# A change to a kernel

A Trainium2 kernel in raw Bass. Each change is traced through the code before it is run; then its result is given, and at the end why.

## The inputs

From the reference program:

~~~python
kernel_name = 'mk_prb_d1_jaxref_r8_9037d1'
_drawn_inputs = setup_inputs
def setup_inputs(seed: int=0):
    np.random.seed(seed)
    _w = jnp.asarray
    def _L0_attn_setup():
        import jax, jax.numpy as jnp
        import numpy as np
        EMBED_DIM = 128
        NUM_HEADS = 16
        HEAD_DIM = EMBED_DIM // NUM_HEADS
        BATCH = 2
        SEQ = 256
        NEG_INF = float('-inf')
        key = jax.random.key(seed)
        k1, k2, k3, k4, k5 = jax.random.split(key, 5)
        return {'query': jax.random.normal(k1, (BATCH, SEQ, EMBED_DIM), dtype=jnp.float32), 'key': jax.random.normal(k2, (BATCH, SEQ, EMBED_DIM), dtype=jnp.float32), 'value': jax.random.normal(k3, (BATCH, SEQ, EMBED_DIM), dtype=jnp.float32), 'in_proj_weight': jax.random.normal(k4, (3 * EMBED_DIM, EMBED_DIM), dtype=jnp.float32) * (1.0 / np.sqrt(EMBED_DIM)), 'out_proj_weight': jax.random.normal(k5, (EMBED_DIM, EMBED_DIM), dtype=jnp.float32) * (1.0 / np.sqrt(EMBED_DIM))}
    _L0_attn_in = _L0_attn_setup()
    def _L0_ffn_setup():
        import jax, jax.numpy as jnp
        import numpy as np
        H, I, E_ROUTED, TOP_K = (128, 352, 7, 2)
        B, S = (4, 256)
        def _expert(h, g, u, d):
            return jnp.einsum('...i,hi->...h', jax.nn.silu(h @ g.T) * (h @ u.T), d)
        key = jax.random.key(seed)
        ks = jax.random.split(key, 10)
        sc = 0.02
        return {'x': jax.random.normal(ks[0], (B, S, H), dtype=jnp.float32), 'sg': jax.random.normal(ks[1], (I, H), dtype=jnp.float32) * sc, 'su': jax.random.normal(ks[2], (I, H), dtype=jnp.float32) * sc, 'sd': jax.random.normal(ks[3], (H, I), dtype=jnp.float32) * sc, 'rg': jax.random.normal(ks[4], (E_ROUTED, I, H), dtype=jnp.float32) * sc, 'ru': jax.random.normal(ks[5], (E_ROUTED, I, H), dtype=jnp.float32) * sc, 'rd': jax.random.normal(ks[6], (E_ROUTED, H, I), dtype=jnp.float32) * sc, 'wr': jax.random.normal(ks[7], (E_ROUTED, H), dtype=jnp.float32) * sc, 'rb': jnp.zeros((E_ROUTED,), dtype=jnp.float32)}
    _L0_ffn_in = _L0_ffn_setup()
    _d = {'L0_attn_query': _L0_attn_in['query'], 'L0_attn_key': _L0_attn_in['key'], 'L0_attn_value': _L0_attn_in['value'], 'L0_attn_in_proj_weight': _L0_attn_in['in_proj_weight'], 'L0_attn_out_proj_weight': _L0_attn_in['out_proj_weight'], 'L0_ffn_sg': _L0_ffn_in['sg'], 'L0_ffn_su': _L0_ffn_in['su'], 'L0_ffn_sd': _L0_ffn_in['sd'], 'L0_ffn_rg': _L0_ffn_in['rg'], 'L0_ffn_ru': _L0_ffn_in['ru'], 'L0_ffn_rd': _L0_ffn_in['rd'], 'L0_ffn_wr': _L0_ffn_in['wr'], 'L0_ffn_rb': _L0_ffn_in['rb']}
    _x0 = _d['L0_attn_query']
    _d['L0_attn_query'] = jax.random.normal(jax.random.fold_in(jax.random.key(seed), 1), (16, 256, 128), dtype=_x0.dtype)
    del _x0
    return _d
def setup_inputs(seed=0):
    import zlib
    import numpy as np
    out = dict(_drawn_inputs(seed))
    spreads = {'L0_ffn_rb': (0.0, 0.8)}
    factors = {'L0_ffn_sg': 5.812,
     'L0_ffn_su': 5.644,
     'L0_ffn_sd': 5.678,
     'L0_ffn_rg': 8.0,
     'L0_ffn_ru': 8.0,
     'L0_ffn_rd': 8.0,
     'L0_ffn_wr': 8.0}
    for name, (base, spread) in spreads.items():
        noise = np.random.default_rng([zlib.crc32(name.encode()), seed]).standard_normal(out[name].shape)
        drawn = base * np.exp(spread * noise) if base else spread * noise
        out[name] = jnp.asarray(drawn.astype(out[name].dtype))
    for name, factor in factors.items():
        out[name] = (out[name] * factor).astype(out[name].dtype)
    return out
~~~

## The kernel

This version passes the check below. Parts that the changes do not touch are left out, as marked.

~~~python
from contextlib import ExitStack
import numpy as np
import concourse.bass as bass
from concourse import mybir
F32 = mybir.dt.float32
F32R = mybir.dt.float32r
BF16 = mybir.dt.bfloat16
I32 = mybir.dt.int32
U32 = mybir.dt.uint32
ALU = mybir.AluOpType
ACT = mybir.ActivationFunctionType
AX = mybir.AxisListType
NB, SEQ, EMB = 16, 256, 128
# ... lines 14 to 16 left out
TILES = NB * SEQ // 128
EXPERTS, INNER = 8, 352
ROUTED, TOPK = EXPERTS - 1, 2
TS = 512
# ... lines 21 to 24 left out
NR = NF + NH
NSH = NB * SEQ // TS
NT = NR + NSH
SUB = TS // 128
MT = 3
LIST = UNITS * HS
WHOLE = [r for r in range(NR) if r % 3 != 2 and r != NR - 1]
HALVES = [r for r in range(NR) if r not in WHOLE]
assert len(WHOLE) == NF and len(HALVES) == NH > ROUTED
def subs(r):
    return SUB if r in WHOLE else SUB // 2
def start(r):
    return TS * WHOLE.index(r) if r in WHOLE else TS * NF + HS * HALVES.index(r)
def scattered(r, ring):
    return sum(16 * subs(k) for k in range(r % ring, r + 1, ring))
EARLY = 2
def routed(i):
    return i - EARLY if EARLY <= i < EARLY + NR else None
def shared(i):
    return None if routed(i) is not None else i if i < EARLY else i - NR
def place(c):
    return c if c < EARLY else c + NR
def columns(i):
# ... lines 48 to 58 stand in the diff
    i, m = divmod(u, MT)
    if m == 2 and i - 1 in (EARLY + NR - 1, NT - 1):
        return i - 1
    if m == (1 - turning(i) if i < NT else 0) and i >= 2 and i - 2 not in (EARLY + NR - 1, NT - 1):
        return i - 2
    return None
def attention_parts(c):
    if c < 2:
        return None, 0
    if c < 4:
        return c - 2, MT * (place(c - 2) + 1)
    if c < 6:
        return None, MT * place(c - 4) + 1
    return c - 4, MT * (place(c - 4) + 1)
PARTS = {EARLY + r: EARLY + k for k, r in enumerate((12, 13, 15, 16))}
PARTS.update({place(4): 6, place(5): 7})
RESULT, ADDED, _n = {}, {}, 0
for _u in range(NT * MT + 3):
    if finished(_u) is not None and shared(finished(_u)) is not None:
        _n += 1
        RESULT[shared(finished(_u))] = _n
# ... lines 80 to 82 left out
def updated(c):
    return max(ADDED[c, k] for k in range(TOPK))
def before(c, n):
    return max([0] + [m for m in (RESULT[c], *(ADDED[c, k] for k in range(TOPK))) if m < n])
WB = 3 * 128
# ... lines 88 to 91 left out
GROUP = 4
NG = TILES // GROUP
NK = 6
ROW = EMB + 2
NXG, NYS, NYG = 7, 4, 4
# ... lines 97 to 101 left out
C_ID, C_MASK, C_LT, C_ONE, C_THR, C_IDX, C_TRI = 0, 128, 256, 384, 388, 404, 404 + 2 * NR
# ... lines 103 to 105 left out
S_IN, S_V, S_R, S_OUT, S_ALL = 0, 256, 384, 392, 520
HEAD = 384
PAIRS = ((0, 1), (2, 3))
def constants():
# ... lines 110 to 122 left out
    c[:, C_ROW:C_ROW + TILES] = t // SUB * TS + SUB * p[:, None] + t % SUB
# ... lines 124 to 133 left out
def build(nc, x_d, small_d, rb_d, w_d, const_d, out_d):
    with ExitStack() as ctx:
# ... lines 136 to 139 left out
        x_sb = sb("x_sb", [128, TILES, 128])
# ... lines 141 to 152 left out
        ident = const[:, C_ID:C_ID + 128]
        wd = nc.dram_tensor("wd", (EXPERTS * 128, 2 * WC), F32).ap()
        xs_d = nc.dram_tensor("xs", (LIST, ROW), F32).ap()
        ys_d = nc.dram_tensor("ys", (TOPK * NB * SEQ, EMB), F32).ap()
        qk_d = nc.dram_tensor("qk", (4 * HEADS * 32, 512), F32).ap()
        work = sb("work", [128, 5120])
        ring = sb("ring", [128, 5120], F32R)
        P = [work[:, 1536 * k:1536 * k + 1536] for k in range(2)]
# ... lines 161 to 186 left out
        ones = o_all[:, 1024:1024 + SUB * ROW]
# ... lines 188 to 199 left out
        xg = [xn_flat[:, SUB * ROW * k:SUB * ROW * (k + 1)].rearrange("p (j e) -> p j e", j=SUB) for k in range(NXG)]
        v_flat = v_all[:, :, :].rearrange("p t e -> p (t e)")
        yst = [v_flat[:, 512 * k:512 * k + 512] for k in range(NYS)]
        s_b = [v_flat[:, 2048 + 512 * k:2560 + 512 * k] for k in range(2)]
        hf = [v_flat[:, 3072 + 512 * k:3584 + 512 * k] for k in range(2)]
        ysb = [work[:, 4096 + 512 * k:4608 + 512 * k] for k in range(2)]
        yg = [[work[:, 1024 * a + 512 * k:1024 * a + 512 * k + 512].rearrange("p (j e) -> p j e", j=SUB)
               for k in range(TOPK)] for a in range(NYG)]
        fr = [ring[:, 512 * k:512 * k + 512] for k in range(10)]
        hh, hl = [qk_h[0], qk_l[0]], fr[4:6]
        xth, xtl = fr[1:3], [fr[3], fr[6]]
        def attention(c):
            k = attention_parts(c)[0]
            if k is None:
                return (fr[7], fr[9]) if c % 2 == 0 else (fr[8], fr[0])
            return xh_all[:, k * TS:(k + 1) * TS], xl_all[:, k * TS:(k + 1) * TS]
        ids = xn_all[:, :, EMB].bitcast(U32)
        gains = xn_all[:, :, EMB + 1]
        ps = ctx.enter_context(nc.psum_tensor("ps", [128, 8, 512], F32))
        S = [ps[:, h, 0:HEAD] for h in range(4)]
        T = [ps[:, 4 + h % 2, 0:HEAD] for h in range(4)]
        J, X = ps[:, 6, :], ps[:, 7, :]
        negm = ps[:, PAIRS[1][1], HEAD:HEAD + 8].rearrange("p (h t) -> p h t", t=2)
        TX = [ps[:, 4 + k, 0:256] for k in range(3)]
        VB = [ps[:, 4 + k, 0:272] for k in range(3)]
        G, U, Y = [ps[:, k, :] for k in (0, 1)], [ps[:, k, :] for k in (2, 3)], [ps[:, k, :] for k in (4, 5)]
        XT, YT = ps[:, 6, :], ps[:, 7, :]
        def ub(u):
            return Y[1] if u == 2 else U[u % 2]
# ... lines 229 to 235 left out
        names = ("pq pk hq hk lq lk S max0 max1 mhi mx Mt q4b ST ex sel PV OT T xc rc nm busy "
                 "xn xp xT xh xl V va lg tT oT wcp wlo wzg wsp rs var0 var rt rx selb id0 id1 cnts cnt pos tabs "
                 "split stz pad kzero kone mexp0 ones1 onesb vz v1 "
                 "G U s mul hh hl dn Yc YT yo xgT xth xtl oh ol ob out")
# ... lines 240 to 252 left out
        out_v = out_d.rearrange("b (s p) e -> p (b s) e", p=128)
# ... lines 254 to 281 left out
        def _(sp):
            for k in range(NG):
                part = slice(GROUP * k, GROUP * k + GROUP)
                sp.dma_start(x_sb[:, part, :], x_v[:, part, :]).then_inc(s_in[k], 16)
                if k == 0:
                    sp.dma_start(const[:, :], const_d).then_inc(s_cst, 16)
                    sp.dma_start(small[:, :], small_d).then_inc(s_sml, 16)
            sp.dma_start(rb[:, :], rb_d.partition_broadcast(128)).then_inc(s_rb, 16)
            def load_expert(e):
                if e >= 2:
                    sp.wait_ge(s["wsp"], e - 1)
                else:
                    sp.wait_ge(s["stz"], e + 1)
                whole, parts, _ = expert_loads(e)
                sp.dma_start(blocks[e % 2][:, 0:2, :, :], w_v[:, whole:whole + 2, :, :]).then_inc(s_wld[e % 2], 16)
                for t, a, z in parts:
                    sp.dma_start(blocks[e % 2][:, 2, 0:2, a:z], w_v[:, t, 0:2, a:z]).then_inc(s_wld[e % 2], 16)
                    sp.dma_start(blocks[e % 2][a:z, 2, 2, :], w_v[a:z, t, 2, :]).then_inc(s_wld[e % 2], 16)
            def store_expert(e):
                sp.wait_ge(s["wsp"], e + 1)
                sp.dma_start(wd[128 * e:128 * e + 128, :], wb[e % 3][:, :].bitcast(F32)).then_inc(s_wd[e % 3], 16)
            def heads_rows(b, r, a, z):
                rows = qk_d[b % 4 * 512:b % 4 * 512 + 512, a:z]
                return rows.rearrange("(g x) c -> g x c", x=32)[:, HD * r:HD * r + HD, :]
            sp.wait_ge(s["kzero"], 1)
            sp.wait_ge(s["kone"], 1)
            for b in range(4):
                sp.dma_start(heads_rows(b, 3, 0, 512), qk_f[:, :]).then_inc(s_one, 16)
            for n in STEPS:
                b, j = quad(n)
                if j == 2 and isb(b + 3):
                    sp.wait_ge(s["lq"], b + 4)
                    sp.wait_ge(s["lk"], b + 4)
                    if isb(b - 1):
                        sp.wait_ge(s["ST"], 8 * b)
                    hi, lo = qk_h[(b + 3) % 2], qk_l[(b + 3) % 2]
                    for r, q, k in ((0, hi, hi), (1, lo, hi), (2, hi, lo)):
                        for a, z, src in ((0, 512, q),) if q is k else ((0, 256, q), (256, 512, k)):
                            sp.dma_start(heads_rows(b + 3, r, a, z),
                                         src[:, a:z].bitcast(F32)).then_inc(s_qd[(b + 3) % 2], 16)
                if isq(n + NK):
                    m = n + NK
                    sp.wait_ge(s_qd[m // 4 % 2], stored(m // 4))
                    if isq(n):
                        sp.wait_ge(s["ST"], 2 * n + 2)
                    else:
                        sp.wait_ge(s_one, 64)
                    row = m // 4 % 4 * 512 + m % 4 * 128
                    sp.dma_start(qk4[m % NK].bitcast(F32), qk_d[row:row + 128, :]).then_inc(s_qk[m % NK], 16)
# ... lines 331 to 334 left out
                if n == -1:
                    sp.wait_ge(s["ones1"], 1)
                for k in range(emptied(n - 1), emptied(n)):
                    rows = xs_d[TS * k:TS * (k + 1), :].rearrange("(p j) e -> p (j e)", j=SUB)
                    sp.dma_start(rows, ones).then_inc(s_zero, 16)
            def load_weights(w):
                if w > NR + 1:
                    return
                if 1 <= w <= NR:
                    e = sp.value_load(etab[0:1, w - 1:w], min_val=0, max_val=ROUTED - 1)
                    rows = bass.ds(e * 128, 128)
                else:
                    rows = slice(ROUTED * 128, EXPERTS * 128)
                for m in range(MT):
                    if w >= 3:
                        sp.wait_ge(s["dn"], MT * (w - 4 + EARLY) + m + 1)
                    cols = slice(2 * WB * m, 2 * WB * (m + 1))
                    sp.dma_start(wb[w % 3][:, cols].bitcast(F32), wd[rows, cols]).then_inc(s_wb[w % 3][m], 16)
            def load_tokens(i):
                if i >= NR:
                    return
                if i >= NXG:
                    k = i - NXG
                    sp.wait_ge(s_ys[k % NYS], scattered(k, NYS))
                rows = xs_d[start(i):start(i) + 128 * subs(i), :].rearrange("(p j) e -> p j e", j=subs(i))
                sp.dma_start(xg[i % NXG][:, 0:subs(i), :], rows).then_inc(s_xg[i % NXG], 16)
            def load_results(c):
                if c >= NSH:
                    return
                if c >= NYG:
                    sp.wait_ge(s["ob"], updated(c - NYG))
                for k in range(TOPK):
                    row = k * NB * SEQ + TS * c
                    sp.dma_start(yg[c % NYG][k], ys_d[row:row + TS, :].rearrange("(p j) e -> p j e", j=SUB))\
                        .then_inc(s_yg[c % NYG], 16)
            sp.wait_ge(s["tabs"], 1)
            for k in range(3):
                sp.wait_ge(s_wd[k], 16 * len(range(k, EXPERTS, 3)))
            for w in range(3):
                load_weights(w)
            for sent_part in s_disp:
                sp.wait_ge(sent_part, TILES // 2 * 16)
            sp.wait_ge(s["lg"], NB)
            for r in range(3):
                load_tokens(r)
            for r in range(NR):
                load_tokens(r + 3)
                load_weights(r + 3)
            for r in range(NR - NYS, NR):
                sp.wait_ge(s_ys[r % NYS], scattered(r, NYS))
            for c in range(NYG):
# ... lines 386 to 394 stand in the diff
            pool.wait_ge(s_cst, 16)
            pool.tensor_copy(qk_f[:, 256:512], const[:, C_ONE:C_ONE + 1].to_broadcast([128, 256])).then_inc(s["kone"], 1)
            for buf in mexp:
                pool.memset(buf[:, :, :].bitcast(F32), 0.0).then_inc(s["mexp0"], 1)
            pool.memset(ones, 1.0).then_inc(s["ones1"], 1)
            for f in range(5, NB, 2):
                pool.wait_ge(s["rs"], f // 2 + 1)
                for t in (2 * f, 2 * f + 1):
                    last = pool.tensor_scalar(xn_all[:, t, 0:EMB], x_sb[:, t, :], mv[:, t, 0:1], rstd[:, t:t + 1],
                                              ALU.subtract, ALU.mult)
                last.then_inc(s["xp"], 1)
            for k, buf in enumerate(v_sb):
                pool.memset(buf, 0.0).then_inc(s["vz"], 1)
                pool.wait_ge(s["vz"], k + 1)
                pool.memset(buf[:, :, :, HD:HD + 1], 1.0).then_inc(s["v1"], 1)
            pool.memset(ones_b[:, :], 1.0).then_inc(s["onesb"], 1)
            def split_block(e, k):
                part, high, low = WB * k, 2 * WB * k, 2 * WB * k + WB
                if k == 0:
# ... lines 414 to 416 left out
                pool.tensor_copy(wb[e % 3][:, high:high + WB], stage[e % 2][:, part:part + WB]).then_inc(s["wcp"], 1)
                pool.wait_ge(s["wcp"], MT * e + k + 1)
                for c in range(0, WB, 128):
                    a, h, z = part + c, high + c, low + c
                    last = pool.tensor_tensor(wb[e % 3][:, z:z + 128], stage[e % 2][:, a:a + 128],
                                              wb[e % 3][:, h:h + 128].bitcast(F32), ALU.subtract)
                last.then_inc(s["wlo"], 1)
# ... lines 424 to 435 left out
            def sends(first, last):
                for m in range(first, last):
# ... lines 438 to 444 left out
            for n in STEPS:
                b, j = quad(n)
                between = max(sent(n - 1), sent(n) - 1)
                if isq(n):
                    for k, pair in enumerate(PAIRS[::-1]):
# ... lines 450 to 459 left out
            def attention_low(c, j):
                high, low = attention(c)
                part = slice(128 * j, 128 * j + 128)
                if j == 0:
                    pool.wait_ge(s["oh"], c + 1)
                last = pool.tensor_tensor(low[:, part], o_all[:, c * TS + 128 * j:c * TS + 128 * j + 128],
                                          high[:, part].bitcast(F32), ALU.subtract)
                if j == SUB - 1:
                    last.then_inc(s["ol"], 1)
            for c in range(EARLY):
                for j in range(SUB):
                    attention_low(c, j)
            for i in range(NR):
                pool.wait_ge(s["yo"], i + 1)
                for j in range(subs(i)):
                    if EARLY + i in PARTS:
                        attention_low(PARTS[EARLY + i], j)
                    row = xg[i % NXG][:, j, EMB:EMB + 1].bitcast(U32)
                    pool.indirect_dma_start(out=ys_d, out_offset=bass.IndirectOffsetOnAxis(ap=row, axis=0),
                                            in_=yst[i % NYS][:, EMB * j:EMB * j + EMB], in_offset=None,
                                            bounds_check=TOPK * NB * SEQ - 1, oob_is_err=False)\
                        .then_inc(s_ys[i % NYS], 16)
            for i in range(EARLY + NR, NT):
                if i in PARTS:
                    for j in range(SUB):
                        attention_low(PARTS[i], j)
        @block.scalar
        def _(act):
# ... lines 488 to 491 left out
            def deviations(k):
                act.wait_ge(s["var"], 2 * k + 2)
                part = slice(GROUP * k, GROUP * k + GROUP)
                act.activation(std[:, part], mv[:, part, 1], ACT.Sqrt, bias=eps[:, 0:1]).then_inc(s_std, 1)
            def values(f):
                act.wait_ge(s["V"], f + 1)
                both = VB[f % 3].rearrange("p (t c) -> p t c", t=2)
                act.activation(v_all[:, 2 * f:2 * f + 2, :], both[:, :, 0:128], ACT.Copy)
                act.activation(logit[:, :, 2 * f:2 * f + 2], both[:, :, 128:136].rearrange("p t e -> p e t"),
                               ACT.Copy).then_inc(s["lg"], 1)
            def queries(m):
                if isq(m):
# ... lines 504 to 506 left out
                    act.activation(q4b[m % 2], J[:, 0:256], ACT.Copy).then_inc(s["q4b"], 1)
            def unscaled(n):
# ... lines 509 to 513 left out
                act.activation(xo[c % 2][:, :, j, :, :], view[:, :, :, 0:HD + 1], ACT.Copy).then_inc(s["xc"], 1)
            def step(n):
# ... lines 516 to 518 left out
                if isq(n):
                    for k, pair in enumerate(PAIRS[::-1]):
# ... lines 521 to 525 left out
                        part = P[n % 2][:, HEAD * pair[0]:HEAD * pair[0] + 2 * HEAD]
                        act.activation(part.rearrange("p (k h q) -> p h k q", h=2, q=128),
# ... lines 528 to 531 left out
                if j in (0, 1) and isb(b + 3):
# ... lines 533 to 535 left out
                    act.activation(qk_h[(b + 3) % 2][:, 256 * j:256 * j + 256], side_out(n), ACT.Copy)\
                        .then_inc(s["hk" if j else "hq"], 1)
                c = turned(n)
                if c is not None:
# ... lines 540 to 544 left out
                    act.activation(o_all[:, c * SEQ:(c + 1) * SEQ], side_out(n), ACT.Copy).then_inc(s["oT"], 1)
                if n in N_COUNT:
                    k = N_COUNT.index(n)
                    act.wait_ge(s["cnts"], k + 1)
                    act.activation(rt_buf[:, 1 - k, 0:ROUTED * TILES], side_out(n)[:, 0:ROUTED * TILES], ACT.Copy)\
                        .then_inc(s["cnt"], 1)
                if isq(n - 1):
# ... lines 552 to 556 left out
                    act.activation(ot[:, :], J[:, 256:512], ACT.Copy).then_inc(s["OT"], 1)
                if n >= 0:
                    queries(n + 2)
                if j == 0 and isb(b):
# ... lines 561 to 564 left out
                    act.activation(v_sb[b % 2][:, :, :, 0:HD],
                                   v_all[:, 2 * b:2 * b + 2, :].rearrange("p s (h d) -> p s h d", h=HEADS), ACT.Copy)\
# ... lines 567 to 570 left out
                if n == NQ - 1:
                    load_table(2, ACT.Silu)
            deviations(0)
            deviations(1)
            def high_tokens(f):
                act.wait_ge(s["xT"], f + 1)
                act.activation(xh_all[:, f * SEQ:(f + 1) * SEQ], TX[f % 3], ACT.Copy).then_inc(s["xh"], 1)
            high_tokens(0)
            for f in range(NB):
                if f + 1 < NB:
                    high_tokens(f + 1)
                if f % 2 and f // 2 + 2 < NG:
                    deviations(f // 2 + 2)
                values(f)
                for n in FRONT.get(f, ()):
                    step(n)
            queries(0)
            load_table(1, ACT.Exp)
            def attention_high(c):
                if c >= EARLY:
                    act.wait_ge(s["dn"], attention_parts(c)[1])
                act.activation(attention(c)[0], o_all[:, c * TS:(c + 1) * TS], ACT.Copy).then_inc(s["oh"], 1)
            for n in range(NQ):
                step(n)
# ... lines 595 to 611 stand in the diff
                    return
                act.wait_ge(s["xgT"], r + 1)
                if r >= 2:
                    act.wait_ge(s["U"], MT * (i - 1))
# ... lines 616 to 626 stand in the diff
                sooner = m == 2 and finished(u) is not None
                if sooner:
                    result(i - 1)
                if u < NT * MT:
                    gate(u)
                if u == 0:
                    step(NQ)
                if u == 2:
                    step(NQ + 1)
                if u == 4:
                    step(NQ + 2)
                if i + 1 < NT and m == turning(i):
                    tokens_high(i + 1)
                if m == 0 and i in PARTS:
                    attention_high(PARTS[i])
                if m == 2 and i >= 1 and not sooner:
                    result(i - 1)
                if u < NT * MT:
                    high(u)
        @block.tensor
        def _(pe):
            def mm3(out, wh, wl, xh_, xl_, start, stop):
                pe.matmul(out, wh, xh_, start=start, stop=False, skip_group_check=True)
                pe.matmul(out, wh, xl_, start=False, stop=False, skip_group_check=True)
                return pe.matmul(out, wl, xh_, start=False, stop=stop, skip_group_check=True)
            def values(f):
# ... lines 653 to 655 left out
                for t in range(2):
                    cols = slice(f * SEQ + 128 * t, f * SEQ + 128 * t + 128)
                    for k, (lh, w) in enumerate(((xh_all, small_h), (xl_all, small_h), (xh_all, small_l))):
                        last = pe.matmul(VB[f % 3][:, 136 * t:136 * t + 136], lh[:, cols], w[:, S_V:S_R + 8],
                                         start=(t == 0 and k == 0), stop=(k == 2), skip_group_check=True)
                last.then_inc(s["V"], 1)
            def bank_read(n):
# ... lines 663 to 667 left out
                if turned(n) is not None:
# ... lines 669 to 671 left out
            def has_side(n):
                b, j = quad(n)
                return j in (0, 1) and isb(b + 3) or turned(n) is not None or n in N_COUNT
            def side(n):
                b, j = quad(n)
                out = side_out(n)
                if j in (0, 1) and isb(b + 3):
# ... lines 679 to 681 left out
                    cols, o = slice((b + 3) * SEQ, (b + 4) * SEQ), S_IN + 128 * j
                    mm3(out, small_h[:, o:o + 128], small_l[:, o:o + 128], xh_all[:, cols], xl_all[:, cols],
                        True, True).then_inc(s["pk" if j else "pq"], 1)
                c = turned(n)
                if c is not None:
                    pe.wait_ge(s["nm"], c + 1)
                    for t in range(2):
                        last = pe.transpose(out[:, 128 * t:128 * t + 128], on[c % 2][:, t, :], ident)
                    last.then_inc(s["tT"], 1)
                if n in N_COUNT:
# ... lines 692 to 694 left out
                    for k, choice in enumerate(chosen):
                        last = pe.matmul(out[:, 0:ROUTED * TILES], counted[:, :], choice, start=(k == 0),
                                         stop=(k == 1), skip_group_check=True)
                    last.then_inc(s["cnts"], 1)
            def rows_of(h):
                return slice(32 * h, 32 * h + 32)
# ... lines 701 to 716 left out
            def scores(n, half):
                m = n + 3
                (a, b), (c, d) = PAIRS[half], PAIRS[1 - half]
                if isq(m):
                    pe.wait_ge(s_qk[m % NK], m // NK * 16 + 16)
                    if m:
                        pe.wait_ge(s[("max0", "mx")[half]], m)
                if isq(n):
                    pe.wait_ge(s["q4b"], n + 1)
                    if n or half:
                        pe.wait_ge(s["ex"], 2 * n + half)
# ... lines 728 to 751 left out
            def sums(n):
# ... lines 753 to 761 left out
                for h in range(4):
                    last = pe.matmul(J[32 * h:32 * h + 32, 384:512], v_sb[b % 2][:, 1, 4 * j + h, :],
                                     p[:, h // 2, h % 2, 0, :], start=False, stop=True,
                                     skip_group_check=True)
                last.then_inc(s["PV"], 1)
            def step(n):
# ... lines 768 to 772 left out
                if isq(n - 2):
# ... lines 774 to 777 left out
                    for t in range(2):
                        last = pe.transpose(X[:, 128 * t:128 * t + 128], ot[:, 128 * t:128 * t + 128], ident)
                    last.then_inc(s["T"], 1)
# ... lines 781 to 791 left out
            def tokens_across(f):
# ... lines 793 to 800 left out
                for t in range(2):
                    last = pe.transpose(TX[f % 3][:, 128 * t:128 * t + 128], xn_all[:, 2 * f + t, 0:EMB], ident)
                last.then_inc(s["xT"], 1)
# ... lines 804 to 821 left out
                    idle(1 if f in FRONT else 3)
                for n in FRONT.get(f, ()):
                    if n == -3:
                        pe.wait_ge(s_prep, N_PREP)
                        pe.wait_ge(s["lq"], 2)
                        pe.wait_ge(s["lk"], 2)
                    step(n)
            pe.wait_ge(s["lg"], NB - 1)
            maxima(0)
            idle(2)
            pe.wait_ge(s["lg"], NB)
            def weights(u, k):
                a = 2 * WB * (u % MT) + 128 * k
                buf = wb[loaded(u // MT) % 3]
                return buf[:, a:a + 128], buf[:, a + WB:a + WB + 128]
            def weights_in(u):
                w = loaded(u // MT)
                pe.wait_ge(s_wb[w % 3][u % MT], 16 * (w // 3 + 1))
            def tokens(i):
                r, c = routed(i), shared(i)
# ... lines 842 to 850 stand in the diff
                if m == 0 and routed(i) is not None:
                    pe.wait_ge(s["xth"], routed(i) + 1)
                    pe.wait_ge(s["xtl"], routed(i) + 1)
                if u == 2:
# ... lines 855 to 864 stand in the diff
                    pe.wait_ge(s["max0"], NQ)
                    pe.wait_ge(s["mx"], NQ)
                    weights_in(0)
                    half(0, ub(0), 1, "U")
                if n == NQ - 2:
                    half(0, G[0], 0, "G")
                if n == NQ - 1:
                    weights_in(1)
                    half(1, ub(1), 1, "U")
                    half(1, G[1], 0, "G")
            def down(u):
                i, m = u // MT, u % MT
                z = columns(i)
                y = Y[i % 2][:, 0:z]
                if m == 0 and i >= 2:
                    pe.wait_ge(s["Yc"], i - 1)
                c = shared(i)
                if m == 0 and c is not None:
# ... lines 883 to 893 stand in the diff
                    return
                pe.wait_ge(s_xg[r % NXG], 16 * (r // NXG + 1))
                if r:
                    pe.wait_ge(s["xtl"], r)
                for k in range(subs(r)):
# ... lines 899 to 913 stand in the diff
                    gate_up(u)
                if u == 2:
                    step(NQ + 1)
                if u == 4:
                    step(NQ + 2)
                    pe.wait_ge(s["OT"], NQ)
                    pe.wait_ge(s["q4b"], NQ)
                if i + 1 < NT and m == turning(i):
                    tokens_in(i + 1)
                if 2 <= u < NT * MT + 2:
                    down(u - 2)
                if u == MT + 2:
                    pe.wait_ge(s["xc"], NQ)
                    pe.wait_ge(s["oT"], NB)
                if finished(u) is not None:
                    result_out(finished(u))
        @block.vector
        def _(dve):
            def statistics(k):
                part = range(GROUP * k, GROUP * k + GROUP)
                dve.wait_ge(s_in[k], 16)
                for t in part:
                    last = dve.bn_stats(stats[:, t, :], x_sb[:, t, :])
                last.then_inc(s["var"], 1)
                dve.wait_ge(s["var"], 2 * k + 1)
                for t in part:
                    last = dve.bn_aggr(mv[:, t, :], stats[:, t, :])
                last.then_inc(s["var"], 1)
            def normal(k):
                part = slice(GROUP * k, GROUP * k + GROUP)
                dve.wait_ge(s_std, k + 1)
                dve.reciprocal(rstd[:, part], std[:, part]).then_inc(s["rs"], 1)
                dve.wait_ge(s["var"], 2 * k + 2)
                dve.wait_ge(s["rs"], k + 1)
                for f in (2 * k, 2 * k + 1):
                    if f >= 4 and f % 2:
                        continue
                    for t in (2 * f, 2 * f + 1):
                        last = dve.tensor_scalar(xn_all[:, t, 0:EMB], x_sb[:, t, :], mv[:, t, 0:1], rstd[:, t:t + 1],
                                                 ALU.subtract, ALU.mult)
                    last.then_inc(s["xn"], 1)
            def routing():
# ... lines 956 to 964 left out
                def summed(out, ap):
                    rt(dve.tensor_reduce(out, ap[:, 0:n, :].rearrange("p e t -> p t e"), AX.X, ALU.add))
# ... lines 967 to 973 left out
                rt(dve.tensor_tensor(a, logit[:, 0:n, :], rb[:, 0:n].unsqueeze(2).to_broadcast([128, n, TILES]), ALU.add))
                largest(r_s[:, 0, :], r_a)
                yield
                rt(dve.tensor_tensor(b, a, over(r_s[:, 0, :]), ALU.subtract))
                rt(dve.scalar_tensor_tensor(c, b, 0.0, falling, ALU.is_ge, ALU.mult))
# ... lines 979 to 985 left out
                rt(dve.scalar_tensor_tensor(b, first, -4.0, a, ALU.mult, ALU.add))
# ... lines 987 to 989 left out
                rt(dve.tensor_tensor(c, c, falling, ALU.mult))
# ... lines 991 to 1001 left out
                rt(dve.tensor_scalar(r_s[:, 1, :], r_s[:, 4, :], 1.0, None, ALU.add))
                rt(dve.reciprocal(gains, r_s[:, 1, :]))
                rt(dve.tensor_tensor(wt[:, :], r_s[:, 4, :], gains, ALU.mult))
                yield
                dve.wait_ge(s["cnt"], 1)
                rt(dve.tensor_tensor_scan(sums, counts, counts, 0.0, ALU.add, ALU.max))
                rt(dve.tensor_tensor(total, ends, past, ALU.subtract))
# ... lines 1009 to 1012 left out
                rt(dve.tensor_reduce(count2, rt_buf[:, 2, 0:16 * n].rearrange("p (e s k) -> p s e k", s=2, k=8),
                                     AX.X, ALU.add))
                yield
                rt(dve.tensor_tensor(odd, odd, pairs, ALU.subtract))
                tri = const[:, C_TRI:C_TRI + n * n].rearrange("p (e k) -> p e k", k=n)
                below = [rt_buf[:, 2, n * n * k:n * n * (k + 1)].rearrange("p (e k) -> p e k", k=n) for k in range(2)]
                for k, number in enumerate((odd, pairs)):
                    rt(dve.tensor_tensor(below[k], number.unsqueeze(1).to_broadcast([128, n, n]), tri, ALU.mult))
                yield
                rt(dve.tensor_reduce(ends2, rt_buf[:, 2, 0:2 * n * n].rearrange("p (s e k) -> p s e k", s=2, k=n),
                                     AX.X, ALU.add))
                rt(dve.tensor_tensor(begins2, ends2, count2, ALU.subtract))
                rt(dve.scalar_tensor_tensor(limit, pairs, float(TS), past, ALU.mult, ALU.add))
                yield
                rt(dve.tensor_scalar(other, odd_begins, -float(HS), float(HS * (UNITS - 1)), ALU.mult, ALU.add))
                rt(dve.scalar_tensor_tensor(shift, pair_ends, -float(TS), other, ALU.mult, ALU.add))
                rt(dve.scalar_tensor_tensor(pair_begins, pair_begins, float(TS), past, ALU.mult, ALU.subtract))
                yield
                dve.wait_ge(s["cnt"], 2)
                rt(dve.tensor_tensor(a, a, cum[:, 0:n, :], ALU.add))
                rt(dve.tensor_tensor(c, a, limit.unsqueeze(2).to_broadcast([128, n, TILES]), ALU.is_ge))
                yield
                rt(dve.tensor_tensor(c, c, shift.unsqueeze(2).to_broadcast([128, n, TILES]), ALU.mult))
                rt(dve.tensor_tensor(a, a, pair_begins.unsqueeze(2).to_broadcast([128, n, TILES]), ALU.add))
                yield
                rt(dve.tensor_tensor(a, a, c, ALU.add))
                rt(dve.tensor_tensor(c, a, first, ALU.mult))
                yield
                summed(r_s[:, 0, :], r_c)
                rt(dve.tensor_tensor(c, a, second, ALU.mult))
# ... lines 1043 to 1049 left out
                for k in range(2):
                    index = const[:, C_IDX + NR * k:C_IDX + NR * (k + 1)]
                    part = ended[:, NR * n * k:NR * n * (k + 1)].rearrange("p (i e) -> p i e", e=n)
                    rt(dve.tensor_tensor(part, index.unsqueeze(2).to_broadcast([128, NR, n]),
                                         r_e[:, 5 + k, 0:n].unsqueeze(1).to_broadcast([128, NR, n]), ALU.is_ge))
                yield
                rt(dve.tensor_reduce(rt_buf[:, 4, 0:2 * NR], ended.rearrange("p (i e) -> p i e", e=n), AX.X, ALU.add))
# ... lines 1057 to 1059 left out
            def scaled(c):
# ... lines 1061 to 1068 left out
                dve.tensor_tensor(on[c % 2][:, :, :].rearrange("p t (j d) -> p (t j) d", d=HD), sums[:, :, 0:HD],
                                  rden[:, :].unsqueeze(2).to_broadcast([128, 32, HD]), ALU.mult).then_inc(s["nm"], 1)
            route = routing()
            def step(n):
# ... lines 1073 to 1076 left out
                def maximum(half):
                    a, b = PAIRS[half]
                    dve.wait_ge(s["S"], 2 * m + half + 1)
                    if half == 0 and m:
                        dve.wait_ge(s["mx"], m)
                    dve.tensor_reduce(blockmax[:, a:b + 1, 0:3],
                                      ps[:, a:b + 1, 0:HEAD].rearrange("p h (k c) -> p h k c", c=128),
                                      AX.X, ALU.max).then_inc(s[("max0", "max1")[half]], 1)
                def negative():
# ... lines 1086 to 1096 left out
                    dve.tensor_tensor(slots[:, :, :, R_MAX + 1], negm, slots[:, :, :, R_MAX].bitcast(F32),
                                      ALU.subtract).then_inc(s["mx"], 1)
# ... lines 1099 to 1108 left out
                if j in (0, 1) and isb(b + 3):
# ... lines 1110 to 1112 left out
                    part = slice(256 * j, 256 * j + 256)
                    dve.tensor_tensor(qk_l[(b + 3) % 2][:, part], side_out(n), qk_h[(b + 3) % 2][:, part].bitcast(F32),
                                      ALU.subtract).then_inc(s["lk" if j else "lq"], 1)
# ... lines 1116 to 1119 left out
                if n in N_TURN:
# ... lines 1121 to 1123 left out
                    dve.tensor_scalar(ids[:, a:z], const[:, C_ROW + a:C_ROW + z], float(NB * SEQ), None, ALU.add)
# ... lines 1125 to 1132 left out
            def low_tokens(f):
                cols = slice(f * SEQ, (f + 1) * SEQ)
                dve.wait_ge(s["xh"], f + 1)
                dve.tensor_tensor(xl_all[:, cols], TX[f % 3], xh_all[:, cols].bitcast(F32), ALU.subtract)\
# ... lines 1137 to 1143 left out
            dve.tensor_tensor(small_l[:, :], small[:, :], small_h[:, :].bitcast(F32), ALU.subtract)\
                .then_inc(s["split"], 1)
            low_tokens(0)
            normal(1)
            for f in range(NB):
                if f + 1 < NB:
                    low_tokens(f + 1)
                k = f // 2 + 2
                if k < NG:
                    normal(k) if f % 2 else statistics(k)
                if f == 3:
                    for out, src in ((ident_r, ident), (mask_b, const[:, C_MASK:C_MASK + 128]),
                                     (lt_b, const[:, C_LT:C_LT + 128]), (ident_b, ident)):
                        dve.tensor_copy(out[:, :], src).then_inc(s_prep, 1)
                for n in FRONT.get(f, ()):
                    step(n)
            for n in range(NQ + 1):
                step(n)
            def tokens_low(i):
                r = routed(i)
                if r is None:
                    return
                dve.wait_ge(s["xth"], r + 1)
# ... lines 1167 to 1192 stand in the diff
                    weights = xg[r % NXG][:, 0:z, EMB + 1:ROW].to_broadcast([128, z, EMB])
                    dve.tensor_tensor(yst[r % NYS][:, 0:128 * z].rearrange("p (j e) -> p j e", j=z),
# ... lines 1195 to 1205 stand in the diff
                nonlocal updates
                rows = x_sb[:, SUB * c:SUB * c + SUB, :]
                dve.wait_ge(s_yg[c % NYG], 16 * TOPK * (c // NYG + 1))
                if before(c, ADDED[c, k]):
                    dve.wait_ge(s["ob"], before(c, ADDED[c, k]))
                dve.tensor_tensor(rows, yg[c % NYG][k], rows, ALU.add).then_inc(s["ob"], 1)
                updates += 1
                assert updates == ADDED[c, k]
            for u in range(NT * MT + 3):
                i, m = u // MT, u % MT
                if u == 2:
                    step(NQ + 1)
                if u < NT * MT:
                    product(u)
                if i + 1 < NT and m == turning(i):
                    tokens_low(i + 1)
                if finished(u) is not None:
                    result(finished(u))
                for c, k in added(u)[:1]:
                    add(c, k)
                if u < NT * MT:
                    low(u)
                for c, k in added(u)[1:]:
                    add(c, k)
def kernel(**inputs):
# ... lines 1231 to 1233 left out
    gate = np.concatenate([f["ffn_sg"][None], f["ffn_rg"]]).reshape(TPX, 128, EMB).transpose(2, 0, 1)
    up = np.concatenate([f["ffn_su"][None], f["ffn_ru"]]).reshape(TPX, 128, EMB).transpose(2, 0, 1)
    down = np.concatenate([f["ffn_sd"][None], f["ffn_rd"]]).transpose(0, 2, 1).reshape(TPX, 128, EMB)
# ... lines 1237 to 1248 left out
    out = nc.dram_tensor("out", (NB, SEQ, EMB), F32, kind="ExternalOutput").ap()
    build(nc, *aps, out)
    return run_bass_kernel_spmd(nc, [arrays], core_ids=[0]).results[0]["out"]
~~~

## The check

Each version is built for the chip and then run in the instruction-level simulator with its race detector on. The run must end, and the outputs must be finite and agree with the reference within bounds. A version can fail by a data race, a semaphore race, a deadlock, NaN or inf, wrong values, a read of memory that it has not written, or a refusal by the build. The simulator fills memory that was never written with NaN and refuses most reads of bytes that still belong to an earlier tile.

## Change 1, to the kernel above

~~~diff
--- before.py
+++ after.py
@@ -48,11 +48,13 @@
     return TS if routed(i) is None else 128 * subs(routed(i))
 def loaded(i):
     return 0 if i < EARLY else min(i - EARLY, NR) + 1
-ADDS = {6: [(0, 0)], 7: [(0, 1)], 8: [(1, 0)], 9: [(1, 1)], 10: [(2, 0)], 11: [(2, 1)], 12: [(3, 0)],
-        13: [(3, 1), (4, 0)], 14: [(4, 1)], 15: [(5, 0)], 16: [(5, 1), (6, 0)], 17: [(6, 1)], 18: [(7, 0)],
-        19: [(7, 1)]}
+ADDS = {6: [(0, 0)], 7: [(0, 1), (1, 0)], 8: [(1, 1)], 9: [(2, 0)], 10: [(2, 1), (3, 0)], 11: [(3, 1)], 12: [(4, 0)],
+        13: [(4, 1), (5, 0)], 14: [(5, 1)], 15: [(6, 0)], 16: [(6, 1), (7, 0)], 17: [(7, 1)]}
 def added(u):
     return ADDS.get(u - MT * (EARLY + NR), ())
+def pieces(u):
+    z = columns(u // MT)
+    return [(0, z)] if u < NT * MT - 1 else [(0, z // 2), (z // 2, z)]
 def turning(i):
     return 1 if columns(i) == TS else 0
 def finished(u):
@@ -386,9 +388,11 @@
                 load_results(c)
             for c in range(NSH):
                 load_results(c + NYG)
-                sp.wait_ge(s["ob"], max(RESULT[c], updated(c)))
-                sp.dma_start(out_v[:, SUB * c:SUB * c + SUB, :], x_sb[:, SUB * c:SUB * c + SUB, :]).then_inc(s["out"], 16)
-            sp.wait_ge(s["out"], NSH * 16)
+                for k, (a, z) in enumerate(pieces(MT * place(c) + MT - 1)):
+                    sp.wait_ge(s["ob"], max(RESULT[c], updated(c)) + k)
+                    part = slice(SUB * c + a // 128, SUB * c + z // 128)
+                    sp.dma_start(out_v[:, part, :], x_sb[:, part, :]).then_inc(s["out"], 16)
+            sp.wait_ge(s["out"], (NSH + 1) * 16)
         @block.gpsimd
         def _(pool):
             pool.memset(qk_f[:, 0:256], 0.0).then_inc(s["kzero"], 1)
@@ -595,17 +599,17 @@
                 if n in (NQ - 3, NQ - 2):
                     attention_high(n - NQ + 3)
             def gate(u):
-                act.wait_ge(s["G"], u + 1)
                 if u >= 2:
                     act.wait_ge(s["mul"], u - 1)
-                z = columns(u // MT)
-                act.activation(s_b[u % 2][:, 0:z], G[u % 2][:, 0:z], ACT.Silu).then_inc(s["s"], 1)
+                for k, (a, z) in enumerate(pieces(u)):
+                    act.wait_ge(s["G"], u + 1 + k)
+                    act.activation(s_b[u % 2][:, a:z], G[u % 2][:, a:z], ACT.Silu).then_inc(s["s"], 1)
             def high(u):
-                act.wait_ge(s["mul"], u + 1)
                 if u >= 2:
                     act.wait_ge(s["dn"], u - 1)
-                z = columns(u // MT)
-                act.activation(hh[u % 2][:, 0:z], hf[u % 2][:, 0:z], ACT.Copy).then_inc(s["hh"], 1)
+                for k, (a, z) in enumerate(pieces(u)):
+                    act.wait_ge(s["mul"], u + 1 + k)
+                    act.activation(hh[u % 2][:, a:z], hf[u % 2][:, a:z], ACT.Copy).then_inc(s["hh"], 1)
             def tokens_high(i):
                 r = routed(i)
                 if r is None:
@@ -616,11 +620,11 @@
                 z = columns(i)
                 act.activation(xth[r % 2][:, 0:z], XT[:, 0:z], ACT.Copy).then_inc(s["xth"], 1)
             def result(i):
-                act.wait_ge(s["dn"], MT * (i + 1))
                 if i >= 2:
                     act.wait_ge(s["YT"], i - 1)
-                z = columns(i)
-                act.activation(ysb[i % 2][:, 0:z], Y[i % 2][:, 0:z], ACT.Copy).then_inc(s["Yc"], 1)
+                for k, (a, z) in enumerate(pieces(MT * i + MT - 1)):
+                    act.wait_ge(s["dn"], MT * (i + 1) + k)
+                    act.activation(ysb[i % 2][:, a:z], Y[i % 2][:, a:z], ACT.Copy).then_inc(s["Yc"], 1)
             act.wait_ge(s["va"], NB)
             for u in range(NT * MT + 3):
                 i, m = u // MT, u % MT
@@ -842,9 +846,10 @@
                 if r is not None:
                     return xth[r % 2][:, 0:columns(i)], xtl[r % 2][:, 0:columns(i)]
                 return xh_all[:, c * TS:(c + 1) * TS], xl_all[:, c * TS:(c + 1) * TS]
-            def half(u, out, k, ev):
-                i = u // MT
-                mm3(out[:, 0:columns(i)], *weights(u, k), *tokens(i), True, True).then_inc(s[ev], 1)
+            def half(u, out, k, ev, piece=0):
+                a, z = pieces(u)[piece]
+                xh_, xl_ = tokens(u // MT)
+                mm3(out[:, a:z], *weights(u, k), xh_[:, a:z], xl_[:, a:z], True, True).then_inc(s[ev], 1)
             def gate_up(u):
                 i, m = u // MT, u % MT
                 weights_in(u)
@@ -855,10 +860,11 @@
                     pe.wait_ge(s["ex"], 2 * NQ)
                     half(u, ub(u), 1, "U")
                 pe.wait_ge(s["s"], u - 1)
-                half(u, G[u % 2], 0, "G")
-                if u > 2:
-                    pe.wait_ge(s["mul"], u - 1)
-                    half(u, ub(u), 1, "U")
+                for piece in range(len(pieces(u))):
+                    half(u, G[u % 2], 0, "G", piece)
+                    if u > 2:
+                        pe.wait_ge(s["mul"], u - 1)
+                        half(u, ub(u), 1, "U", piece)
             for n in range(NQ + 1):
                 step(n)
                 if n == NQ - 3:
@@ -883,11 +889,12 @@
                     pe.wait_ge(s["oh"], c + 1)
                     pe.wait_ge(s["ol"], c + 1)
                     mm3(y, small_h[:, S_OUT:S_OUT + 128], small_l[:, S_OUT:S_OUT + 128], *attention(c), True, False)
-                pe.wait_ge(s["hh"], u + 1)
-                pe.wait_ge(s["hl"], u + 1)
-                last = mm3(y, *weights(u, 2), hh[u % 2][:, 0:z], hl[u % 2][:, 0:z],
-                           m == 0 and c is None, m == MT - 1)
-                last.then_inc(s["dn"], 1)
+                for k, (a, b) in enumerate(pieces(u)):
+                    pe.wait_ge(s["hh"], u + 1 + k)
+                    pe.wait_ge(s["hl"], u + 1 + k)
+                    last = mm3(y[:, a:b], *weights(u, 2), hh[u % 2][:, a:b], hl[u % 2][:, a:b],
+                               m == 0 and c is None, m == MT - 1)
+                    last.then_inc(s["dn"], 1)
             def tokens_in(i):
                 r = routed(i)
                 if r is None:
@@ -899,15 +906,16 @@
                     last = pe.transpose(XT[:, 128 * k:128 * k + 128], xg[r % NXG][:, k, 0:EMB], ident)
                 last.then_inc(s["xgT"], 1)
             def result_out(i):
-                pe.wait_ge(s["Yc"], i + 1)
                 if i:
                     if routed(i - 1) is not None:
                         pe.wait_ge(s["yo"], routed(i - 1) + 1)
                     else:
                         pe.wait_ge(s["ob"], RESULT[shared(i - 1)])
-                for k in range(columns(i) // 128):
-                    last = pe.transpose(YT[:, 128 * k:128 * k + 128], ysb[i % 2][:, 128 * k:128 * k + 128], ident)
-                last.then_inc(s["YT"], 1)
+                for k, (a, z) in enumerate(pieces(MT * i + MT - 1)):
+                    pe.wait_ge(s["Yc"], i + 1 + k)
+                    for part in (slice(b, b + 128) for b in range(a, z, 128)):
+                        last = pe.transpose(YT[:, part], ysb[i % 2][:, part], ident)
+                    last.then_inc(s["YT"], 1)
             for u in range(NT * MT + 3):
                 i, m = u // MT, u % MT
                 if 2 <= u < NT * MT:
@@ -1167,26 +1175,27 @@
                 z = columns(i)
                 dve.tensor_tensor(xtl[r % 2][:, 0:z], XT[:, 0:z], xth[r % 2][:, 0:z].bitcast(F32), ALU.subtract).then_inc(s["xtl"], 1)
             def product(u):
-                dve.wait_ge(s["s"], u + 1)
-                dve.wait_ge(s["U"], u + 1)
                 if u >= 2:
                     dve.wait_ge(s["hh"], u - 1)
                     dve.wait_ge(s["hl"], u - 1)
-                z = columns(u // MT)
-                dve.tensor_tensor(hf[u % 2][:, 0:z], ub(u)[:, 0:z], s_b[u % 2][:, 0:z], ALU.mult).then_inc(s["mul"], 1)
+                for k, (a, z) in enumerate(pieces(u)):
+                    dve.wait_ge(s["s"], u + 1 + k)
+                    dve.wait_ge(s["U"], u + 1 + k)
+                    dve.tensor_tensor(hf[u % 2][:, a:z], ub(u)[:, a:z], s_b[u % 2][:, a:z], ALU.mult)\
+                        .then_inc(s["mul"], 1)
             def low(u):
-                dve.wait_ge(s["hh"], u + 1)
                 if u >= 2:
                     dve.wait_ge(s["dn"], u - 1)
-                z = columns(u // MT)
-                dve.tensor_tensor(hl[u % 2][:, 0:z], hf[u % 2][:, 0:z], hh[u % 2][:, 0:z].bitcast(F32),
-                                  ALU.subtract).then_inc(s["hl"], 1)
+                for k, (a, z) in enumerate(pieces(u)):
+                    dve.wait_ge(s["hh"], u + 1 + k)
+                    dve.tensor_tensor(hl[u % 2][:, a:z], hf[u % 2][:, a:z], hh[u % 2][:, a:z].bitcast(F32),
+                                      ALU.subtract).then_inc(s["hl"], 1)
             updates = 0
             def result(i):
                 nonlocal updates
                 r, c = routed(i), shared(i)
-                dve.wait_ge(s["YT"], i + 1)
                 if r is not None:
+                    dve.wait_ge(s["YT"], i + 1)
                     if r >= NYS:
                         dve.wait_ge(s_ys[r % NYS], scattered(r - NYS, NYS))
                     z = subs(r)
@@ -1195,11 +1204,13 @@
                                       YT[:, 0:128 * z].rearrange("p (j e) -> p j e", j=z), weights, ALU.mult)\
                         .then_inc(s["yo"], 1)
                 else:
-                    rows = x_sb[:, SUB * c:SUB * c + SUB, :]
                     if before(c, RESULT[c]):
                         dve.wait_ge(s["ob"], before(c, RESULT[c]))
-                    dve.tensor_tensor(rows, YT.rearrange("p (t e) -> p t e", t=SUB), rows, ALU.add)\
-                        .then_inc(s["ob"], 1)
+                    for k, (a, z) in enumerate(pieces(MT * i + MT - 1)):
+                        dve.wait_ge(s["YT"], i + 1 + k)
+                        rows = x_sb[:, SUB * c + a // 128:SUB * c + z // 128, :]
+                        dve.tensor_tensor(rows, YT[:, a:z].rearrange("p (t e) -> p t e", e=EMB), rows, ALU.add)\
+                            .then_inc(s["ob"], 1)
                     updates += 1
                     assert updates == RESULT[c]
             def add(c, k):
~~~

### Trace

1. The hunks in order.
- `ADDS` is retimed: last key 17 instead of 19, same 16 pairs. `pieces(u)` gives (0,256),(256,512) for u = NT*MT-1 alone, else (0,z).
- SP: shared tile c = 7 goes out by two DMAs; the final wait is (NSH+1)*16 on `out`.
- ACT: `gate`, `high` and `result` loop over pieces (G, s_b, hf, hh, Y, ysb; semaphores G, s, mul, hh, dn, Yc).
- PE: `half`, `gate_up`, `down` and `result_out` loop over pieces (banks G, U, Y, YT; semaphores G, U, dn, YT).
- DVE: `product`, `low` and the shared branch of `result` loop over pieces (mul, hl, ob).

2. Which shared tiles finish when? NT = NR+8 and EARLY = 2. Relative to MT*(EARLY+NR), `finished` gives c=2 at 6, c=3 at 9, c=4 at 12, c=5 at 15, c=6 at 18. Since NT-1 is in the special tuple, c=7 comes at 20. The loop runs to relative 20, because `range(NT*MT + 3)` ends there. The last add is at 17, so RESULT[7] is the final update, and its extra `ob` increment shifts no later number. `updates` rises once for that pair and still matches.

3. Could the retimed adds deadlock against SP? SP loads c+4 only after `ob` reaches updated(c), then waits for max(RESULT[c], updated(c)).
- Load 4: updated(0) at relative 7; first use is at 12.
- Load 5: updated(1) at 8; first use is at 13.
- Load 6: SP passes c=1, then updated(2) at 10; first use is at 15.
- Load 7: updated(3) at 11; first use is at 16.
Each load precedes its use on DVE, and none depends on a later add. The first add stays at 6, after the routed results, the last of which finish at relative 2. There is no cycle.

4. Do updates to one x_sb tile stay ordered? `if before(c, ADDED[c, k])` waits for the previous update of c. For c=7 the adds come at 16 and 17, and the result at 20 waits on `before(c, RESULT[c])`. The two result pieces touch disjoint rows, 28:30 and 30:32. SP waits RESULT[7]+0 and then +1 for the same halves. The order holds. The DMA count is 7+2 = 9 = NSH+1.

5. Counts for the last u = L = NT*MT-1. G, U, s, mul, hh, hl and dn each reach L+2 in place of L+1. Consumers wait L+1 and then L+2. Yc and YT reach NT and NT+1, and their waits are i+1+k with i = NT-1. In `result`, dn is awaited at MT*NT+k, which is L+1+k. One engine raises each of these counts, so no different increment can meet a wait.

6. Does a cycle exist among the pieces? PE issues G0, U0, G1, U1, and waits only mul >= L-1, which is unit L-2 done. ACT does s0, s1; DVE does mul0, mul1; ACT then does hh0, hh1; DVE does hl0, hl1. PE `down(L)` comes two trips later. Every wait points backwards.

7. Accumulation bits. `half` calls mm3 with start True per piece. The second start clears bits over the 2 KiB bank, but piece 0 has finished its three matmuls, and only bits are cleared, not data. In `down(L)`, m == 2, so start is `m == 0 and c is None` = False. The attention product opened the whole bank with start True, so both halves accumulate. The numbers stay right.

8. Does anything hold PE off a bank while another engine reads its first half? Take G. `G` is `ps[:, k, :]`, 512 fp32, exactly one bank. L % 2 picks one of them, and both pieces use it. PE:
`half(u, G[u % 2], 0, "G", piece)`, then `pe.wait_ge(s["mul"], u - 1)`, then U piece 0, then the loop returns to G piece 1. ACT: `act.wait_ge(s["G"], u + 1 + k)` then reads `G[u % 2][:, a:z]`. With k = 0, ACT starts at G = L+1, and nothing makes PE wait for s = L+1 before writing columns 256:512 of the same bank. PE's waits cover s >= L-1 and mul >= L-1, both about earlier units.

9. Is that a conflict although the columns differ? The Trainium skill, PSUM page, says that two engines on one bank and quadrant at once raise a PSUM collision even with disjoint columns, and that the guard must be per bank. All 128 partitions are used, so every quadrant is shared. Overlap in time is likely: after the G0 increment PE has only three 256-column matmuls for U0, near 0.33 µs warm, while the ScalarE page gives an immediate-operand ACTIVATE 186 ns + 0.833·256, about 0.4 µs.

10. U next. DVE `product` piece 0 reads `ub(u)[:, 0:256]` after U = L+1 and s = L+1. PE may be writing U piece 1 to that bank, since its wait is only mul >= L-1. The same unguarded pair arises.

11. Y. ACT `result` piece 0 reads Y[:,0:256] after dn = MT*NT, while PE goes on to the matmuls of `down(L)` piece 1, after hh and hl at L+2. By then ACT is past `high`, and it can be in the Y copy. No wait on Yc precedes piece 1.

12. YT. DVE adds YT[:,0:256] after YT = NT, while PE transposes into YT[:,256:512], waiting only for Yc = NT+1. Again the bank is shared.

13. Was the bank ordered before? Formerly one G increment followed all 512 columns, and PE's next write to that bank, two units later, waited s >= u-1, that is, the reader's end. So the earlier code guarded whole banks and the split removes that guard in the last unit. The attention banks' waits are partly left out and settle nothing here.

14. Operand legality: 256-column slices of fp32 and fp32r, two innermost blocks of 128, `rearrange` with e=EMB giving t = 2 or 4. No new engine touches PSUM, and DVE reads one PSUM input each time.

15. Weighing: counts, values and progress hold. The fault is four same-bank pairs without order in the last unit, met first at G with PE writing piece 1 under the ACT Silu of piece 0. The remaining doubt is whether the detector judges by bank or by bytes, since the bytes are disjoint. The forecast is a PSUM bank conflict.

Verdict before the run: it fails with a data race (chance of passing: 35 in 100).

### Result

The version failed with a data race.

~~~text
PsumBankConflict: PSUM bank conflict (core 0): Activation READ(ps) and the earlier PE WRITE(ps) both use PSUM bank 0, partitions 0-31, and nothing orders them: the earlier instruction is PE instruction #3458 and engine Activation is only synchronized with PE instructions through #3452.
Prior Instruction I-9473 :  PE Matmult out=[dt.float32@ps_set+256:[[4096, 128], [1, 256]]] in=[dt.float32r@sb_xh_all_set+3840:[[4096, 128], [1, 256]], dt.float32r@sb_wb0_set+1920:[[2304, 128], [1, 128]]] start_tensor_calc=False stop_tensor_calc=True tile_size=(128, 128) tile_position=(0, 0)  update:S[s_G]++1
Current Instruction I-4150 : ACT Activation wait:S[s_G]>=93 out=[dt.float32@sb_v_all_set+2048:[[4096, 128], [1, 256]]] in=[dt.float32@ps_set:[[4096, 128], [1, 256]], 0, 1, 0] func=ActivationFunctionType.Silu  update:S[s_s]++1
~~~

## Trying a fix

Step 8 found it: Activation's Silu at S[s_G]>=93 reads piece 0 of bank 0 while PE #3458 writes columns 256:512, and only PE through #3452 is awaited. Steps 10 to 12 name the U, Y and YT twins. Separate, already drained banks for the second pieces keep the overlap.

~~~diff
--- before.py
+++ after.py
@@ -604,5 +604,5 @@
                 for k, (a, z) in enumerate(pieces(u)):
                     act.wait_ge(s["G"], u + 1 + k)
-                    act.activation(s_b[u % 2][:, a:z], G[u % 2][:, a:z], ACT.Silu).then_inc(s["s"], 1)
+                    act.activation(s_b[u % 2][:, a:z], G[(u + k) % 2][:, a:z], ACT.Silu).then_inc(s["s"], 1)
             def high(u):
                 if u >= 2:
@@ -625,5 +625,5 @@
                 for k, (a, z) in enumerate(pieces(MT * i + MT - 1)):
                     act.wait_ge(s["dn"], MT * (i + 1) + k)
-                    act.activation(ysb[i % 2][:, a:z], Y[i % 2][:, a:z], ACT.Copy).then_inc(s["Yc"], 1)
+                    act.activation(ysb[i % 2][:, a:z], (Y[i % 2], XT)[k][:, a:z], ACT.Copy).then_inc(s["Yc"], 1)
             act.wait_ge(s["va"], NB)
             for u in range(NT * MT + 3):
@@ -860,10 +860,10 @@
                     pe.wait_ge(s["ex"], 2 * NQ)
                     half(u, ub(u), 1, "U")
-                pe.wait_ge(s["s"], u - 1)
                 for piece in range(len(pieces(u))):
-                    half(u, G[u % 2], 0, "G", piece)
+                    pe.wait_ge(s["s"], u - 1 + piece)
+                    half(u, G[(u + piece) % 2], 0, "G", piece)
                     if u > 2:
-                        pe.wait_ge(s["mul"], u - 1)
-                        half(u, ub(u), 1, "U", piece)
+                        pe.wait_ge(s["mul"], u - 1 + piece)
+                        half(u, ub(u + piece), 1, "U", piece)
             for n in range(NQ + 1):
                 step(n)
@@ -882,5 +882,6 @@
                 i, m = u // MT, u % MT
                 z = columns(i)
-                y = Y[i % 2][:, 0:z]
+                y = Y[i % 2], XT
+                halves = pieces(MT * i + MT - 1)
                 if m == 0 and i >= 2:
                     pe.wait_ge(s["Yc"], i - 1)
@@ -889,11 +890,16 @@
                     pe.wait_ge(s["oh"], c + 1)
                     pe.wait_ge(s["ol"], c + 1)
-                    mm3(y, small_h[:, S_OUT:S_OUT + 128], small_l[:, S_OUT:S_OUT + 128], *attention(c), True, False)
-                for k, (a, b) in enumerate(pieces(u)):
-                    pe.wait_ge(s["hh"], u + 1 + k)
-                    pe.wait_ge(s["hl"], u + 1 + k)
-                    last = mm3(y[:, a:b], *weights(u, 2), hh[u % 2][:, a:b], hl[u % 2][:, a:b],
+                    oh_, ol_ = attention(c)
+                    for k, (a, b) in enumerate(halves):
+                        mm3(y[k][:, a:b], small_h[:, S_OUT:S_OUT + 128], small_l[:, S_OUT:S_OUT + 128],
+                            oh_[:, a:b], ol_[:, a:b], True, False)
+                for k, (a, b) in enumerate(halves):
+                    if k < len(pieces(u)):
+                        pe.wait_ge(s["hh"], u + 1 + k)
+                        pe.wait_ge(s["hl"], u + 1 + k)
+                    last = mm3(y[k][:, a:b], *weights(u, 2), hh[u % 2][:, a:b], hl[u % 2][:, a:b],
                                m == 0 and c is None, m == MT - 1)
-                    last.then_inc(s["dn"], 1)
+                    if b == z or len(pieces(u)) > 1:
+                        last.then_inc(s["dn"], 1)
             def tokens_in(i):
                 r = routed(i)
@@ -915,5 +921,5 @@
                     pe.wait_ge(s["Yc"], i + 1 + k)
                     for part in (slice(b, b + 128) for b in range(a, z, 128)):
-                        last = pe.transpose(YT[:, part], ysb[i % 2][:, part], ident)
+                        last = pe.transpose((YT, Y[(i + 1) % 2])[k][:, part], ysb[i % 2][:, part], ident)
                     last.then_inc(s["YT"], 1)
             for u in range(NT * MT + 3):
@@ -1182,5 +1188,5 @@
                     dve.wait_ge(s["s"], u + 1 + k)
                     dve.wait_ge(s["U"], u + 1 + k)
-                    dve.tensor_tensor(hf[u % 2][:, a:z], ub(u)[:, a:z], s_b[u % 2][:, a:z], ALU.mult)\
+                    dve.tensor_tensor(hf[u % 2][:, a:z], ub(u + k)[:, a:z], s_b[u % 2][:, a:z], ALU.mult)\
                         .then_inc(s["mul"], 1)
             def low(u):
@@ -1210,5 +1216,6 @@
                         dve.wait_ge(s["YT"], i + 1 + k)
                         rows = x_sb[:, SUB * c + a // 128:SUB * c + z // 128, :]
-                        dve.tensor_tensor(rows, YT[:, a:z].rearrange("p (t e) -> p t e", e=EMB), rows, ALU.add)\
+                        dve.tensor_tensor(rows, (YT, Y[(i + 1) % 2])[k][:, a:z].rearrange("p (t e) -> p t e", e=EMB),
+                                          rows, ALU.add)\
                             .then_inc(s["ob"], 1)
                     updates += 1
~~~

Second pieces use the other G and U banks after s and mul reach L, XT after its last routed tokens, and the other Y after Yc reaches NT+1. Thus no reader of a first piece shares a bank with PE. The last tile accumulates into two opened banks, and `dn` keeps its totals. The new waits concern unit L-1 and point backwards. The remaining risk is a left-out line or a fault hidden so far. Chance of passing: 85 in 100.

The patched version passed the check.

The pass confirms that the patched version orders the accesses that share a bank, on the path the simulator took; it was not run on a chip. The patch cures the fault: two pieces stay in all stages, with PE waiting on unit L-1 before G and U piece 1, and `XT` taking the last tile's second half of Y. The U, Y and YT hunks were not run alone. No left-out line was guessed at.

## Why change 1 failed

The deciding rule is on the Trainium skill's PSUM page: accesses of two engines are kept apart by bank and quadrant, not by address. Before the change one increment followed all columns of a bank, and the wait on its reader came before PE wrote there again. By that page an overlap on a chip raises `PSUM_COLLISION` and mostly returns wrong reads; the failing version was not run there.

The trace in hindsight. The forecast was right, and by the real cause: steps 8 and 9 decided it. Step 6 is false where it says that PE "waits only mul >= L-1": `pe.wait_ge(s["s"], u - 1)` also precedes the pieces, as step 8 states. The result settles the doubt of step 15: the checker judges by bank although the bytes are disjoint. The U, Y and YT pairs of steps 10 to 12 follow from the code, but the failing run stopped at G; the patched version has none of them.

To carry over. When a matmul output in one PSUM bank is split into pieces so that a reader can start early, check that the writer of the next piece waits for that reader, or uses another bank or other 32-partition quadrants; disjoint columns do not separate them.
